# A change to a kernel

A Trainium2 kernel in Tile. Each change is traced through the code before it is run; then its result is given, and at the end why.

## The inputs

From the reference program:

~~~python
kernel_name = 'mk_decoder_preln_d1_seqx_r4_360aa9'
~~~

The reference program's inputs, by name, type and shape:

~~~text
x: float32 [8, 112, 512]
ctx_2048: float32 [8, 375, 512]
L0_attn_Wqkv_w: float32 [1536, 512]
L0_attn_Wqkv_b: float32 [1536]
L0_xattn_ln_w: float32 [512]
L0_xattn_ln_b: float32 [512]
L0_xattn_wq: float32 [2048, 512]
L0_xattn_wq_scale: float32 []
L0_xattn_q_in_scale: float32 [512]
L0_xattn_wqx: float32 [2048, 512]
L0_xattn_wqx_scale: float32 []
L0_xattn_qx_in_scale: float32 [512]
L0_xattn_wk: float32 [1024, 512]
L0_xattn_wk_scale: float32 []
L0_xattn_k_in_scale: float32 [512]
L0_xattn_wv: float32 [1024, 512]
L0_xattn_wv_scale: float32 []
L0_xattn_v_in_scale: float32 [512]
L0_xattn_w_kv_x: float32 [2048, 512]
L0_xattn_qln_w: float32 [128]
L0_xattn_qln_b: float32 [128]
L0_xattn_kln_w: float32 [128]
L0_xattn_kln_b: float32 [128]
L0_xattn_qxln_w: float32 [128]
L0_xattn_qxln_b: float32 [128]
L0_xattn_kxln_w: float32 [128]
L0_xattn_kxln_b: float32 [128]
L0_xattn_wproj: float32 [512, 4096]
L0_xattn_proj_w_scale: float32 []
L0_xattn_proj_in_scale: float32 []
L0_xattn_proj_smooth: float32 [4096]
L0_ffn_w_gate_up: float32 [4096, 512]
L0_ffn_w_proj: float32 [512, 2048]
~~~

## The kernel

This version passes the check below. Parts that the changes do not touch are left out, as marked.

~~~python
from contextlib import ExitStack
import ml_dtypes
import numpy as np
import concourse.bass as bass
import concourse.tile as tile
from concourse import mybir
from concourse._compat import with_exitstack
from concourse.masks import make_causal_mask, make_identity
F32 = mybir.dt.float32
F32R = mybir.dt.float32r
BF = mybir.dt.bfloat16
U16 = mybir.dt.uint16
AF = mybir.ActivationFunctionType
ALU = mybir.AluOpType
AX = mybir.AxisListType
P = 128
B, S, H = 8, 112, 512
HB = B // 2
SH = HB * S
KC = H // P
NT = B * S // P
SC, NJ, CJ = 375, 3, 125
LN_EPS = 1e-5
RMS_EPS = float(2.0**-23)
FF = 2048
CLIP = float(np.float32(ml_dtypes.bfloat16(1e-8)))
ISD = float(P) ** -0.5
V_QKB, V_LNW, V_LNB, V_INS, V_HLN, V_SM, V_SC = 0, 8, 12, 16, 32, 40, 72
NV = 78
# ... lines 30 to 43 left out
):
    nc = tc.nc
    const = ctx.enter_context(tc.tile_pool(name="const", bufs=1))
    xpool = ctx.enter_context(tc.tile_pool(name="x", bufs=1))
    small = ctx.enter_context(tc.tile_pool(name="small", bufs=4))
    psum = ctx.enter_context(tc.tile_pool(name="psum", bufs=4, space=bass.MemoryType.PSUM))
    dram = ctx.enter_context(tc.tile_pool(name="dram", bufs=1, space=bass.MemoryType.DRAM))
    attention = ctx.enter_context(ExitStack())
    q1 = attention.enter_context(tc.tile_pool(name="q1", bufs=1))
    w2 = attention.enter_context(tc.tile_pool(name="w2", bufs=2))
    own = attention.enter_context(ExitStack())
    q3 = own.enter_context(tc.tile_pool(name="q3", bufs=1))
    count = [0]
    def uid(s):
        count[0] += 1
        return f"{s}_{count[0]}"
    def ps():
        return psum.tile([P, 512], F32, tag="ps", name=uid("ps"))
    def pa():
        return psum.tile([P, 512], F32, tag="pa", name=uid("pa"))
    def sm(what, n, bufs=None):
        return small.tile([P, n], F32, tag=f"{what}{n}", name=uid(what), bufs=bufs)
    xs = []
    for t in range(NT):
        xs.append(xpool.tile([P, H], F32, tag=f"x{t}", name=f"x{t}"))
    def load_x(t):
        nc.sync.dma_start(out=xs[t], in_=x[t * P : (t + 1) * P, :])
    for t in range(4):
        load_x(t)
    vec = const.tile([P, NV], F32, tag="vec", name="vec")
    nc.sync.dma_start(out=vec, in_=vecs)
    ident = const.tile([P, P], F32, tag="ident", name="ident")
    make_identity(nc, ident)
    mask = const.tile([S, S], F32, tag="mask", name="mask")
    make_causal_mask(nc, mask, -10000.0)
    expo = const.tile([P, 16], F32, tag="expo", name="expo")
    nc.gpsimd.memset(expo, -0.5)
    ones1 = const.tile([P, 1], F32, tag="ones1", name="ones1")
    nc.gpsimd.memset(ones1, 1.0)
    gones = const.tile([P, P], BF, tag="gones", name="gones")
# ... lines 84 to 86 left out
    rins = const.tile([P, 16], F32, tag="rins", name="rins")
    nc.vector.reciprocal(rins, vec[:, V_INS : V_INS + 16])
    lnw = const.tile([P, 16], F32, tag="lnw", name="lnw")
    lnb = const.tile([P, 16], F32, tag="lnb", name="lnb")
# ... lines 91 to 94 left out
    rsm = const.tile([P, 32], F32, tag="rsm", name="rsm")
    nc.vector.reciprocal(rsm, vec[:, V_SM : V_SM + 32])
    nc.vector.tensor_scalar_mul(rsm[:, 0:16], rsm[:, 0:16], vec[:, V_SC + 2 : V_SC + 3])
    psc = const.tile([P, 1], F32, tag="psc", name="psc")
    nc.vector.tensor_mul(psc, vec[:, V_SC + 5 : V_SC + 6], vec[:, V_SC + 4 : V_SC + 5])
    epsc = const.tile([P, 4], F32, tag="epsc", name="epsc")
# ... lines 101 to 103 left out
    sgn = const.tile([P, 4], F32, tag="sgn", name="sgn")
    nc.vector.tensor_scalar(sgn, vec[:, V_SC : V_SC + 4], 0.0, 2.0, ALU.is_ge, ALU.mult)
    nc.vector.tensor_scalar_add(sgn, sgn, -1.0)
    hln = const.tile([P, 8], F32, tag="hln", name="hln")
# ... lines 108 to 113 left out
    def col(i):
        return vec[:, i : i + 1]
    def hcol(i):
        return hln[:, i : i + 1]
    def power(dst):
        rows, n = dst.shape
        nc.gpsimd.tensor_tensor(dst, dst, expo[:rows, :n], ALU.pow)
    def pieces(t):
        cut = S - 16 * t
        return (t, slice(16 * t, S), slice(0, cut)), (t + 1, slice(0, P - cut), slice(cut, P))
    def batch_pieces(b):
        return [(t, c, r) for t in (b - 1, b) if 0 <= t < NT for i, r, c in pieces(t) if i == b]
    def norm_stats(src, twice=False):
        st = sm("bst", 6)
        nc.vector.bn_stats(st, src)
        mv = sm("lmv", 2, 8)
        nc.vector.bn_aggr(mv, st)
        r = sm("lr", 1, 8)
        if twice:
            nc.gpsimd.tensor_scalar(r, mv[:, 1:2], 1.0 + LN_EPS, LN_EPS**2, ALU.mult, ALU.add)
        else:
            nc.gpsimd.tensor_scalar_add(r, mv[:, 1:2], LN_EPS)
        power(r)
        return mv, r
    def norm_apply(dst, src, mv, r):
        nc.vector.tensor_scalar(dst, src, mv[:, 0:1], r, ALU.subtract, ALU.mult)
    class Heads:
        def __init__(self, what, rows, n):
            self.what, self.rows, self.n, self.at = what, rows, n, 0
            self.mv = small.tile([P, n, 2], F32, tag=what + "mv", name=uid("mv"))
        def stats(self, *parts):
            for a in parts:
                st = sm("bst", 6)
                nc.vector.bn_stats(st[: self.rows], a)
                nc.vector.bn_aggr(self.mv[: self.rows, self.at, :], st[: self.rows])
                self.at += 1
        def powers(self, groups):
            rows, at = self.rows, 0
            self.r = sm(self.what + "r", self.n)
            for m, eps in groups:
                eps = eps if isinstance(eps, float) else eps[:rows]
                cut = slice(at, at + m)
                nc.gpsimd.tensor_scalar_add(self.r[:rows, cut], self.mv[:rows, cut, 1], eps)
                at += m
            power(self.r[:rows])
        def offsets(self):
            rows = self.rows
            self.nm = sm(self.what + "nm", self.n)
            nc.vector.scalar_tensor_tensor(
                self.nm[:rows], self.mv[:rows, :, 0], -1.0, self.r[:rows], ALU.mult, ALU.mult
            )
        def normalise(self, dst, src, i):
            rows = self.rows
            nc.scalar.activation(
                dst, src, AF.Identity, bias=self.nm[:rows, i : i + 1], scale=self.r[:rows, i : i + 1]
            )
    def round_a(y16, n, pool=None, bufs=2):
        pool = pool or w2
        big = pool.tile([P, n], BF, tag="f8m", name=uid("big"), bufs=bufs)
        nc.scalar.activation(big, y16, AF.Abs, scale=2.0**20)
        nc.vector.tensor_scalar(y16, y16, 448.0, -448.0, ALU.min, ALU.max)
        nc.vector.tensor_scalar(big, big, 448.0 * 2.0**20, 1.5 * 2.0**14, ALU.min, ALU.max)
        t = pool.tile([P, n], F32, tag="f8t", name=uid("f8t"), bufs=bufs)
        nc.gpsimd.tensor_tensor(t, y16, big, ALU.add)
        return t, big
    raws, split = {}, {}
    hlpool, hlkv, wpool = [], [], []
    queue = [(0, what, k) for k in range(KC) for what in (0, 1)]
    for s in range(8):
        queue += [(s, 2, k) for k in range(KC)]
        if s < 3:
            queue += [(s + 1, 1, 0), (s + 1, 1, 1), (s + 1, 0, 0), (s + 1, 0, 1)]
            queue += [(s + 1, 0, 2), (s + 1, 0, 3), (s + 1, 1, 2), (s + 1, 1, 3)]
        elif s < 7:
            queue += [(s + 1, 0, k) for k in range(KC)]
    def load_raw():
        if queue:
            s, what, k = queue.pop(0)
            w = wpool[0].tile([P, 512], F32, tag="w", name=uid("w"))
            nc.sync.dma_start(out=w, in_=wattn[s, what, :, k, :])
            raws[s, what, k] = w
    def split_chunk(s, what, k):
        w = raws.pop((s, what, k))
        pool = hlkv[0] if what == 1 else hlpool[0]
        hi = pool.tile([P, 512], F32R, tag="hl", name=uid("hi"))
        lo = pool.tile([P, 512], F32R, tag="hl", name=uid("lo"))
        if what == 2:
            nc.scalar.copy(hi, w)
            nc.gpsimd.tensor_tensor(lo, w, hi.bitcast(F32), ALU.subtract)
        else:
            if what == 0:
                cuts = [(slice(0, 512), 0 if s < 4 else 3)]
            else:
                cuts = [(slice(0, 256), 1), (slice(256, 512), 2)]
            for cut, m in cuts:
                c = col(V_INS + 4 * m + k)
                nc.scalar.activation(hi[:, cut], w[:, cut], AF.Copy, scale=c)
                nc.vector.scalar_tensor_tensor(
                    lo[:, cut], w[:, cut], c, hi[:, cut].bitcast(F32), ALU.mult, ALU.subtract
                )
        split[s, what, k] = hi, lo
        load_raw()
    HALVES = [(h % 32 + 16) % 32 for h in range(32)]
    gap = ExitStack()
    s0 = gap.enter_context(tc.tile_pool(name="s0", bufs=2))
    xq = [q3.tile([P, KC, B * S], F32R, tag=f"xq{m}", name=f"xq{m}") for m in range(3)]
    xq.append(q1.tile([P, KC, B * S], BF, tag="xq3", name="xq3"))
    normed_x, stats_x = {}, {}
    def normed_stats(t):
        stats_x[t] = norm_stats(xs[t], True)
    def normed_apply(t):
        h = s0.tile([P, H], F32, tag="h", name=uid("h"), bufs=4)
        norm_apply(h, xs[t], *stats_x.pop(t))
        normed_x[t] = h
    qtiles = [(half, k, m) for half in range(2) for k in range(KC) for m in range(4)]
    QT = (range(0, 3), range(3, NT))
    qstate = {}
    def quantise_turn(half, k):
        tp = ps()
        for i, t in enumerate(QT[half]):
            nc.tensor.transpose(
                tp[:, i * P : (i + 1) * P], normed_x[t][:, k * P : (k + 1) * P], ident
            )
        qstate["tp", half, k] = tp
    def quantise(n):
        for _ in range(n):
            t = qstate["next"] = qstate.get("next", -1) + 1
            if t < len(qtiles):
                half, k, m = qtiles[t]
                w = P * len(QT[half])
                if m == 0:
                    if ("tp", half, k) not in qstate:
                        quantise_turn(half, k)
                    qstate["ln"] = qstate.pop(("tp", half, k))[:, :w]
                elif m == 2 and k < KC - 1:
                    quantise_turn(half, k + 1)
                y = qstate["y", t] = s0.tile([P, w], BF, tag="y", name=uid("y"), bufs=3)
                at = slice(4 * m + k, 4 * m + k + 1)
                nc.scalar.activation(
                    y, qstate["ln"], AF.Identity, bias=lnb[:, at], scale=lnw[:, at]
                )
            if 0 <= t - 1 < len(qtiles):
                y = qstate.pop(("y", t - 1))
                qstate["r", t - 1] = round_a(y, y.shape[1], s0, 3)
            if 0 <= t - 3 < len(qtiles):
                half, k, m = qtiles[t - 3]
                tokens = slice(QT[half][0] * P, (QT[half][-1] + 1) * P)
                nc.vector.tensor_tensor(
                    xq[m][:, k, tokens], *qstate.pop(("r", t - 3)), ALU.subtract
                )
    with ExitStack() as st:
        a1 = st.enter_context(tc.tile_pool(name="a1", bufs=1, side="right"))
        first = ExitStack()
        a0 = first.enter_context(tc.tile_pool(name="a0", bufs=2, side="right"))
        def load_qkv(src, pool, bufs):
            ws = []
            for k in range(KC):
                w = pool.tile([P, 512], F32, tag="w", name=uid("w"), bufs=bufs)
                nc.sync.dma_start(out=w, in_=src[:, k, :])
                ws.append(w)
            return ws
        w_qk = [load_qkv(wqkv[i], a0, 8) for i in range(2)]
        tab = a1.tile([P, 4, S], F32, tag="tab", name="tab")
        nc.sync.dma_start(out=tab, in_=rope)
        for t in range(4, NT):
            load_x(t)
        w_v = load_qkv(wqkv[2], a1, 4)
        vb = a1.tile([S, H], F32, tag="vb", name="vb")
        nc.sync.dma_start(out=vb, in_=vbias.partition_broadcast(S))
        hT = a1.tile([P, KC, B * S], F32, tag="hT", name="hT")
        lns, hs = {}, {}
        def ln_apply(t):
            h = s0.tile([P, H], F32, tag="h", name=uid("h"), bufs=4)
            norm_apply(h, xs[t], *lns.pop(t))
            hs[t] = h
        def transposed(tiles):
            n, tps = len(tiles) * P, [ps() for _ in range(KC)]
            for i, t in enumerate(tiles):
                for k in range(KC):
                    nc.tensor.transpose(
                        tps[k][:, i * P : (i + 1) * P], hs[t][:, k * P : (k + 1) * P], ident
                    )
            for k in range(KC):
                nc.scalar.copy(hT[:, k, tiles[0] * P : tiles[0] * P + n], tps[k][:, :n])
        qk = {}
        def project_qk(half, oc):
            pq = pa()
            for k in range(KC):
                nc.tensor.matmul(
                    pq[:, :SH],
                    lhsT=w_qk[oc // 4][k][:, (oc % 4) * P : (oc % 4 + 1) * P],
                    rhs=hT[:, k, half * SH : (half + 1) * SH],
                    start=(k == 0),
                    stop=(k == KC - 1),
                )
            qb = a0.tile([P, HB, S], F32, tag="qb", name=uid("qb"))
            nc.scalar.activation(
                qb.rearrange("p b s -> p (b s)"), pq[:, :SH], AF.Identity, bias=col(V_QKB + oc)
            )
            sw = a0.tile([P, HB, S], F32, tag="sw", name=uid("sw"))
            nc.vector.stream_shuffle(
                sw.rearrange("p b s -> p (b s)"), qb.rearrange("p b s -> p (b s)"), HALVES
            )
            t = 2 * (oc // 4)
            c = tab[:, t : t + 1, :].to_broadcast([P, HB, S])
            s = tab[:, t + 1 : t + 2, :].to_broadcast([P, HB, S])
            d = a1.tile([P, HB, S], F32, tag=f"qk{half}_{oc}", name=f"qk{half}_{oc}")
            nc.gpsimd.tensor_tensor(qb, qb, c, ALU.mult)
            nc.vector.tensor_tensor(sw, sw, s, ALU.mult)
            nc.gpsimd.tensor_tensor(d, qb, sw, ALU.add)
            qk[half, oc] = d
        def values(b):
            pv = ps()
            for k in range(KC):
                nc.tensor.matmul(
                    pv[:S, :],
                    lhsT=hT[:, k, b * S : (b + 1) * S],
                    rhs=w_v[k],
                    start=(k == 0),
                    stop=(k == KC - 1),
                )
            v = a2.tile([S, 16, 33], F32, tag="v", name=uid("v"), bufs=3)
            nc.gpsimd.memset(v[:, :, 32:33], 1.0)
            nc.vector.tensor_tensor(
                v[:, :, 0:32],
                pv[:S, :].rearrange("p (h d) -> p h d", d=32),
                vb.rearrange("p (h d) -> p h d", d=32),
                ALU.add,
            )
            return v
        def scores(b):
            half, i = divmod(b, HB)
            banks = [pa() for _ in range(4)]
            for oc in range(4):
                for r in range(4):
                    rows = slice(32 * r, 32 * r + 32)
                    nc.tensor.matmul(
                        banks[r][:S, oc * S : (oc + 1) * S],
                        lhsT=qk[half, oc][rows, i, :],
                        rhs=qk[half, 4 + oc][rows, i, :],
                        start=True,
                        stop=True,
                    )
            return banks
        def softmaxed(banks):
            ps_ = []
            for r in range(4):
                p = a2.tile([S, 4, S], F32, tag="p", name=uid("p"), bufs=5)
                nc.vector.tensor_tensor(
                    p,
                    banks[r][:S, :SH].rearrange("p (h t) -> p h t", t=S),
                    mask.rearrange("p (o t) -> p o t", o=1).to_broadcast([S, 4, S]),
                    ALU.add,
                )
                nm = sm("amx", 4)
                nc.vector.tensor_reduce(nm[:S], p, AX.X, ALU.max, negate=True)
                nc.gpsimd.tensor_tensor(
                    p, p, nm[:S].rearrange("p (h o) -> p h o", o=1).to_broadcast([S, 4, S]), ALU.add
                )
                nc.scalar.activation(p, p, AF.Exp)
                ps_.append(p)
            return ps_
        def turned(ps_):
            pts = []
            for r in range(4):
                tp = ps()
                for oc in range(4):
                    nc.tensor.transpose(
                        tp[:S, oc * S : (oc + 1) * S], ps_[r][:, oc, :], ident[:S, :S]
                    )
                pt = a2.tile([S, 4, S], F32, tag="pt", name=uid("pt"), bufs=4)
                nc.scalar.copy(pt, tp[:S, :SH].rearrange("p (h t) -> p h t", t=S))
                pts.append(pt)
            return pts
        ots = {}
        def attended(b, v, pts):
            o = a2.tile([S, 16, 32], F32, tag="o", name=uid("o"))
            for g in range(2):
                po = ps()
                for j in range(8):
                    h = 8 * g + j
                    nc.tensor.matmul(
                        po[:S, 33 * j : 33 * j + 33],
                        lhsT=pts[h % 4][:, h // 4, :],
                        rhs=v[:, h, :],
                        start=True,
                        stop=True,
                    )
                po3 = po[:S, : 8 * 33].rearrange("p (h d) -> p h d", d=33)
                ri = sm("ari", 8)
                ri3 = ri[:S].rearrange("p (h o) -> p h o", o=1)
                nc.vector.reciprocal(ri3, po3[:, :, 32:33])
                nc.vector.tensor_tensor(
                    o[:, 8 * g : 8 * g + 8, :], po3[:, :, 0:32], ri3.to_broadcast([S, 8, 32]), ALU.mult
                )
            for t, rows, cut in batch_pieces(b):
                if t not in ots:
                    ots[t] = a2.tile([P, H], F32, tag="ot", name=uid("ot"))
                nc.sync.dma_start(out=ots[t][rows, :], in_=o[cut, :, :].rearrange("p h d -> p (h d)"))
        def added(t):
            nc.gpsimd.tensor_tensor(xs[t], xs[t], ots.pop(t), ALU.add)
        for t in range(4):
            lns[t] = norm_stats(xs[t])
        for t in range(4):
            ln_apply(t)
        transposed(range(4))
        for i, oc in enumerate((0, 4, 1, 5, 2, 6, 3, 7)):
            project_qk(0, oc)
            if i == 1:
                for t in range(4, NT):
                    lns[t] = norm_stats(xs[t])
            elif i == 2:
                for t in range(4, NT):
                    ln_apply(t)
            elif i == 3:
                transposed(range(4, NT))
        for oc in (0, 4, 1, 5, 2, 6, 3, 7):
            project_qk(1, oc)
        first.close()
        a2 = st.enter_context(tc.tile_pool(name="a2", bufs=2, side="right"))
        va, pr, pt = {}, {}, {}
        for b in range(B + 2):
            if b < B:
                va[b] = values(b)
            if b >= 2:
                attended(b - 2, va.pop(b - 2), pt.pop(b - 2))
            if b < B:
                banks = scores(b)
            if 0 <= b - 1 < B:
                pt[b - 1] = turned(pr.pop(b - 1))
            if b < B:
                pr[b] = softmaxed(banks)
            if b >= 3:
                added(b - 3)
                normed_stats(b - 3)
                if b - 3 <= 3:
                    normed_apply(b - 3)
            if b >= 6:
                quantise(4)
    hlpool.append(attention.enter_context(tc.tile_pool(name="hl", bufs=24, side="right")))
    wpool.append(attention.enter_context(tc.tile_pool(name="w", bufs=7, side="right")))
    drained = attention.enter_context(ExitStack())
    s2 = drained.enter_context(tc.tile_pool(name="s2", bufs=2, side="right"))
    hlkv.append(own.enter_context(tc.tile_pool(name="hlkv", bufs=12, side="right")))
    for _ in range(7):
        load_raw()
    for t in range(4, NT):
        normed_apply(t)
    for k in range(KC):
        split_chunk(0, 0, k)
        split_chunk(0, 1, k)
        quantise(5 if k == 3 else 4)
    quantise(2)
    gap.close()
    def both(out_, lhsT, parts, cut, first, last):
        for i, part in enumerate(parts):
            nc.tensor.matmul(
                out_, lhsT=lhsT, rhs=part[:, cut], start=first and i == 0, stop=last and i == 1
            )
    def project_q(u, lhsT):
        u.pq = pa()
        for k in range(KC):
            both(u.pq, lhsT(k), split[u.s, 0, k], slice(0, 512), k == 0, k == KC - 1)
    stats3 = {}
    def project_out(u):
        if u.b == 0:
            return
        t, po = u.b - 1, ps()
        for j in range(4):
            both(po, u.cq[:, j * P : (j + 1) * P], split[u.s, 2, j], slice(0, 512), j == 0, j == 3)
        nc.vector.scalar_tensor_tensor(xs[t], po, psc, xs[t], ALU.mult, ALU.add)
        if u.s == 7:
            stats3[t] = norm_stats(xs[t])
    qTs, kTs, ys_ = {}, {}, {}
    def turn_q(u, ln, pool):
        if u.b == NT:
            return
        tp = ps()
        for j in range(4):
            nc.tensor.transpose(tp[:, j * P : (j + 1) * P], u.q[:, j * P : (j + 1) * P], ident)
        tp3 = tp.rearrange("p (j c) -> p j c", c=P)
        for b, rows, cut in pieces(u.b):
            if (u.s, b) not in qTs:
                qTs[u.s, b] = pool.tile([P, 4, S], F32, tag="qT", name=uid("qT"), bufs=2)
            nc.scalar.activation(
                qTs[u.s, b][:, :, rows], tp3[:, :, cut], AF.Identity, bias=hcol(ln + 1), scale=hcol(ln)
            )
    def weigh(u):
        ri = sm("ri", 4)
        nc.vector.reciprocal(ri[:S], u.sums[:S])
        bc = ri[:S].rearrange("p (h o) -> p h o", o=1).to_broadcast([S, 4, u.p.shape[2]])
        nc.gpsimd.tensor_tensor(u.p, u.p, bc, ALU.mult)
    def smoothed(u, po):
        po3 = po[:, :SH].rearrange("p (h s) -> p h s", s=S)
        r = rsm[:, 4 * u.s : 4 * u.s + 4].rearrange("p (h o) -> p h o", o=1)
        for t, rows, cut in batch_pieces(u.b):
            if (u.s, t) not in ys_:
                ys_[u.s, t] = w2.tile([P, 4, P], BF, tag="f8y", name=uid("y"), bufs=3)
            nc.vector.tensor_tensor(
                ys_[u.s, t][:, :, rows], po3[:, :, cut],
                r.to_broadcast([P, 4, cut.stop - cut.start]), ALU.mult,
            )
    def rounded(u):
        if u.b == 0:
            return
        t, big = round_a(ys_.pop((u.s, u.b - 1)).rearrange("p h s -> p (h s)"), 4 * P)
        u.cq = w2.tile([P, 4 * P], F32R, tag="cq", name=uid("cq"))
        nc.gpsimd.tensor_tensor(u.cq, t, big, ALU.subtract)
    class Unit:
        def __init__(self, i, s, b):
            self.i, self.s, self.b, self.at = i, s, b, 0
    class Own(Unit):
        stages = (("normed", 1), ("turn", 1), ("score", 2), ("weigh", 2), ("turn_p", 3))
        stages += (("attend", 3), ("rounded", 4), ("out", 5))
        def project(self, g):
            tile_ = self.b < NT
            tokens = slice(self.b * P, (self.b + 1) * P)
            if tile_:
                project_q(self, lambda k: xq[0][:, k, tokens])
            advance("rounded", g)
            advance("normed", g)
            if tile_:
                heads = self.heads = Heads("own", P, 6)
                heads.stats(*[self.pq[:, j * P : (j + 1) * P] for j in range(4)])
            advance("score", g)
            advance("turn_p", g)
            advance("out", g)
            self.pkv = pa()
            for m in (0, 1) if tile_ else (1,):
                rows, n = (tokens, P) if m == 0 else (slice(self.b * S, (self.b + 1) * S), S)
                cut = slice(m * 256, (m + 1) * 256)
                for k in range(KC):
                    both(
                        self.pkv[:n, cut], xq[1 + m][:, k, rows], split[self.s, 1, k], cut,
                        k == 0, k == KC - 1,
                    )
            if tile_:
                heads.stats(*[self.pkv[:, j * P : (j + 1) * P] for j in range(2)])
                heads.powers([(4, epsc[:, 0:1]), (2, epsc[:, 1:2])])
            advance("weigh", g)
            advance("attend", g)
            advance("turn", g)
            own_background(self.s, self.b)
        def normed(self):
            self.v = s2.tile([S, 256], F32, tag="v", name=uid("v"), bufs=3)
            if self.b < NT:
                self.heads.offsets()
                self.q = s2.tile([P, 512], F32, tag="q", name=uid("q"))
                self.k = s2.tile([P, 256], F32, tag="k", name=uid("k"))
                for j in range(4):
                    cut = slice(j * P, (j + 1) * P)
                    self.heads.normalise(self.q[:, cut], self.pq[:, cut], j)
                for j in range(2):
                    cut = slice(j * P, (j + 1) * P)
                    self.heads.normalise(self.k[:, cut], self.pkv[:, cut], 4 + j)
            nc.scalar.copy(self.v, self.pkv[:S, 256:512])
        def turn(self):
            turn_q(self, 0, s2)
            if self.b == NT:
                return
            tp = ps()
            for j in range(2):
                nc.tensor.transpose(tp[:, j * P : (j + 1) * P], self.k[:, j * P : (j + 1) * P], ident)
            tp3 = tp[:, : 2 * P].rearrange("p (j c) -> p j c", c=P)
            for b, rows, cut in pieces(self.b):
                if (self.s, b) not in kTs:
                    kTs[self.s, b] = s2.tile([P, 2, S], F32, tag="kT", name=uid("kT"), bufs=2)
                nc.vector.tensor_scalar(
                    kTs[self.s, b][:, :, rows], tp3[:, :, cut], hcol(2), hcol(3), ALU.mult, ALU.add
                )
        def score(self):
            pp = ps()
            qT, kT = qTs.pop((self.s, self.b)), kTs.pop((self.s, self.b))
            for j in range(4):
                nc.tensor.matmul(
# ... lines 589 to 591 left out
            self.pp = pp
            self.nmax = sm("mx", 4)
            nc.vector.tensor_reduce(
                self.nmax[:S], pp[:S, :SH].rearrange("p (h t) -> p h t", t=S), AX.X, ALU.max, negate=True
            )
        def weigh(self):
            self.p = s2.tile([S, 4, S], F32, tag="p", name=uid("p"), bufs=1)
            self.sums = sm("sum", 4)
            for j in range(4):
                nc.scalar.activation(
                    self.p[:, j, :], self.pp[:S, j * S : (j + 1) * S], AF.Exp,
                    bias=self.nmax[:S, j : j + 1], accum_out=self.sums[:S, j : j + 1],
                )
            weigh(self)
        def turn_p(self):
            tp = ps()
            for j in range(4):
                nc.tensor.transpose(tp[:S, j * S : (j + 1) * S], self.p[:, j, :], ident[:S, :S])
            self.pT = s2.tile([S, SH], F32, tag="pT", name=uid("pT"), bufs=1)
            nc.scalar.copy(self.pT, tp[:S, :SH])
        def attend(self):
            po = ps()
            for g in range(2):
                cut = slice(g * 2 * S, (g + 1) * 2 * S)
                nc.tensor.matmul(
                    po[:, cut], lhsT=self.v[:, g * P : (g + 1) * P], rhs=self.pT[:, cut],
                    start=True, stop=True,
                )
            smoothed(self, po)
    class Context(Unit):
        stages = (("normed", 1), ("turn", 1), ("score", 1), ("weigh", 2), ("turn_p", 2))
        stages += (("attend", 2), ("rounded", 2), ("out", 3))
        def project(self, g):
            load_ct(g + 1)
            ct, tile_ = cts.pop(g), self.b < NT
            if tile_:
                xqx = xqxs.pop(g)
                project_q(self, lambda k: xqx[:, k, :])
            advance("normed", g)
            advance("weigh", g)
            if tile_:
                qn = self.qn = Heads("cq", P, 4)
                qn.stats(*[self.pq[:, j * P : (j + 1) * P] for j in range(4)])
                qn.powers([(4, epsc[:, 3:4])])
            advance("out", g)
            kn = self.kn = Heads("ckv", CJ, 6)
            self.pkvs = []
            def keys(j):
                pkv = pa()
                for k in range(KC):
                    nc.tensor.matmul(
                        pkv[:CJ, :],
                        lhsT=ct[:, k, j * CJ : (j + 1) * CJ],
                        rhs=wx[self.s, k],
                        start=(k == 0),
                        stop=(k == KC - 1),
                    )
                self.pkvs.append(pkv)
            def stats(j):
                kn.stats(*[self.pkvs[j][:CJ, i * P : (i + 1) * P] for i in range(2)])
            background("mid", g, 0)
            keys(0)
            if tile_:
                qn.offsets()
                self.q = c2.tile([P, 512], F32, tag="q", name=uid("q"))
                for j in range(4):
                    qn.normalise(self.q[:, j * P : (j + 1) * P], self.pq[:, j * P : (j + 1) * P], j)
            stats(0)
            background("out", g, 0)
            advance("turn_p", g)
            background("mid", g, 1)
            keys(1)
            context_splits(self.s, self.b)
            for turn in range(2):
                background("store", g, turn)
                background("load", g, turn)
                background("in", g, turn)
            stats(1)
            background("out", g, 1)
            advance("attend", g)
            advance("turn", g)
            advance("rounded", g)
            keys(2)
            expand_q(g + 1)
            stats(2)
            kn.powers([(6, LN_EPS)])
            advance("score", g)
        def normed(self):
            self.kn.offsets()
            self.k = c2.tile([CJ, NJ, 256], F32, tag="k", name=uid("k"), bufs=1)
            self.v = c2.tile([CJ, NJ, 256], F32, tag="v", name=uid("v"))
            for j in range(NJ):
                for i in range(2):
                    cut = slice(i * P, (i + 1) * P)
                    self.kn.normalise(self.k[:, j, cut], self.pkvs[j][:CJ, cut], 2 * j + i)
                nc.scalar.copy(self.v[:, j, :], self.pkvs[j][:CJ, 256:512])
        def turn(self):
            turn_q(self, 4, c2)
            self.kT = c2.tile([P, 2, SC], F32, tag="kT", name=uid("kT"), bufs=1)
            for g in range(2):
                tp = ps()
                for j in range(NJ):
                    nc.tensor.transpose(
                        tp[:, j * CJ : (j + 1) * CJ],
                        self.k[:, j, g * P : (g + 1) * P],
                        ident[:CJ, :CJ],
                    )
                nc.vector.tensor_scalar(
                    self.kT[:, g, :], tp[:, :SC], hcol(6), hcol(7), ALU.mult, ALU.add
                )
        def score(self):
            self.p = c2.tile([S, 4, SC], F32, tag="p", name=uid("p"), bufs=1)
            self.sums = sm("sum", 4)
            qT = qTs.pop((self.s, self.b))
            for j in range(4):
                pp = ps()
# ... lines 708 to 713 left out
                )
                nm = sm("cmx", 1)
                nc.vector.tensor_reduce(nm[:S], pp[:S, :SC], AX.X, ALU.max, negate=True)
                nc.scalar.activation(
                    self.p[:, j, :], pp[:S, :SC], AF.Exp, bias=nm[:S], accum_out=self.sums[:S, j : j + 1]
                )
        def weigh(self):
            weigh(self)
        def turn_p(self):
            self.pT = c2.tile([CJ, NJ, SH], F32, tag="pT", name=uid("pT"), bufs=1)
            for j in range(NJ):
                tp = ps()
                for h in range(4):
                    nc.tensor.transpose(
                        tp[:CJ, h * S : (h + 1) * S],
                        self.p[:, h, j * CJ : (j + 1) * CJ],
                        ident[:S, :S],
                    )
                nc.scalar.copy(self.pT[:, j, :], tp[:CJ, :SH])
# ... lines 733 to 749 left out
    live = []
    def advance(stage, g):
        for u in live:
            if u.at < len(u.stages) and u.stages[u.at][0] == stage and u.i + u.stages[u.at][1] <= g:
                getattr(u, stage)()
                u.at += 1
    def own_background(s, b):
        if b < 4:
            split_chunk(s, 2, b)
        if s < 3 and b in (4, 5):
            split_chunk(s + 1, 1, b - 4)
        if b >= 5:
            split_chunk(s + 1, 0, b - 5)
        if b == 7:
            split_chunk(s + 1, 0, 3)
            if s < 3:
                split_chunk(s + 1, 1, 2)
                split_chunk(s + 1, 1, 3)
    NU = FF // 256
    done, chunks = {}, []
    for u in range(NU):
        for name in [("gu", u)] + ([("down", u // 2)] if u % 2 else []):
            done[name] = dram.tile([P, 4, 512], BF, tag=f"{name[0]}{name[1]}", name=uid("done"))
            chunks += [(name, k) for k in range(4)]
    tpool, tern = [], {}
    def tern_load(c):
        (what, i), k = chunks[c]
        w = tpool[0].tile([P, 512], F32, tag="tr", name=uid("tr"), bufs=4)
        nc.sync.dma_start(out=w, in_=(wgu if what == "gu" else wdown)[i, :, k, :])
        tern[c] = w
    def tern_in(c):
        w = tern.pop(c)
        wh = tpool[0].tile([P, 512], BF, tag="tw", name=uid("tw"), bufs=6)
        nc.scalar.activation(wh, w, AF.Copy, scale=0.5)
        aw = tpool[0].tile([P, 512], BF, tag="ta", name=uid("ta"), bufs=4)
        nc.scalar.activation(aw, w, AF.Abs)
        tern[c] = wh, aw
    def tern_mid(c):
# ... lines 788 to 790 left out
        g = tpool[0].tile([P, 512], BF, tag="tg", name=uid("tg"), bufs=2)
        nc.vector.tensor_scalar_max(g, pg, CLIP / 2.0)
        th = tpool[0].tile([P, 512], BF, tag="th", name=uid("th"), bufs=6)
# ... lines 794 to 800 left out
    def tern_out(c):
        wh, th = tern.pop(c)
        nc.gpsimd.tensor_tensor(th, th, wh, ALU.subtract)
        nc.gpsimd.tensor_tensor(th, th, wh, ALU.add)
        tern[c] = th
    def tern_store(c):
        name, k = chunks[c]
        nc.sync.dma_start(out=done[name][:, k, :], in_=tern.pop(c))
    def context_splits(s, b):
        if b < 3:
            split_chunk(s, 2, b)
            if b == 2:
                split_chunk(s, 2, 3)
        elif b >= 4 and s < 7:
            split_chunk(s + 1, 0, b - 4)
            if b == 4:
                load_wx(s + 1)
    def background(stage, g, turn):
        run, lag = {
            "load": (tern_load, -2), "in": (tern_in, -1), "mid": (tern_mid, 0),
            "out": (tern_out, 1), "store": (tern_store, 2),
        }[stage]
        c = 2 * (g - 4 * B - 7 - lag) + turn
        if 0 <= c < len(chunks):
            run(c)
    cts, xqxs, wx = {}, {}, {}
    def load_ct(i):
        if i < len(units):
            t = c1.tile([P, KC, SC], F32, tag="ct", name=uid("ct"), bufs=2)
            nc.sync.dma_start(out=t, in_=ctxT[units[i].b])
            cts[i] = t
    def load_wx(s):
        for k in range(KC):
            w = c1.tile([P, 512], F32, tag="wx", name=uid("wx"), bufs=8)
            nc.sync.dma_start(out=w, in_=wattn[s, 1, :, k, :])
            wx[s, k] = w
    def expand_q(i):
        if i < len(units) and units[i].b < NT:
            b = units[i].b
            t = c2.tile([P, KC, P], F32R, tag="xqx", name=uid("xqx"))
            nc.scalar.copy(t, xq[3][:, :, b * P : (b + 1) * P])
            xqxs[i] = t
    for u in units:
        if u.i == 4 * B:
            own.close()
            c1 = attention.enter_context(tc.tile_pool(name="c1", bufs=1))
            c2 = attention.enter_context(tc.tile_pool(name="c2", bufs=2))
            load_wx(4)
            load_ct(u.i)
            expand_q(u.i)
        elif u.i == 4 * B + 5:
            drained.close()
            tpool.append(attention.enter_context(tc.tile_pool(name="tern", bufs=1)))
        live = [v for v in live if v.at < len(v.stages)]
        u.project(u.i)
        live.append(u)
    g = len(units)
    while live:
        for stage in ("normed", "weigh", "out", "turn_p", "attend", "turn", "rounded", "score"):
            advance(stage, g)
        for turn in range(2):
            background("store", g, turn)
        live = [v for v in live if v.at < len(v.stages)]
        g += 1
    attention.close()
    f1 = ctx.enter_context(tc.tile_pool(name="f1", bufs=1))
    f2 = ctx.enter_context(tc.tile_pool(name="f2", bufs=2))
    halves, wfs = {}, {}
    def load_half(what, i):
        t = f2.tile([P, 4, 512], BF, tag="wh", name=uid("wh"), bufs=4)
        nc.sync.dma_start(out=t, in_=done[what, i])
        halves[what, i] = t
    def expand_w(what, i):
        d = f2.tile([P, 4, 512], F32R, tag=f"wf_{what}", name=uid("wf"))
        t = halves.pop((what, i))
        if what == "gu":
            nc.scalar.activation(d, t, AF.Copy, scale=2.0)
        else:
            nc.gpsimd.tensor_scalar_mul(d, t, 2.0)
        wfs[what, i] = d
    for name in (("gu", 0), ("gu", 1), ("down", 0)):
        load_half(*name)
    expand_w("gu", 0)
    hT = [f1.tile([P, KC, B * S], F32R, tag=f"h3T{m}", name=f"h3T{m}") for m in range(2)]
    CUTS = slice(0, 4 * P), slice(4 * P, NT * P)
    for cols in CUTS:
        n, tps = cols.stop - cols.start, [ps() for _ in range(KC)]
        for i in range(n // P):
            t = cols.start // P + i
            h = f2.tile([P, H], F32, tag="h", name=uid("h"), bufs=4)
            norm_apply(h, xs[t], *stats3[t])
            for k in range(KC):
                nc.tensor.transpose(tps[k][:, i * P : (i + 1) * P], h[:, k * P : (k + 1) * P], ident)
        for k in range(KC):
            nc.scalar.copy(hT[0][:, k, cols], tps[k][:, :n])
# ... lines 896 to 900 left out
    sq = f1.tile([P, B * S], F32, tag="sq", name="sq")
    ys = [f1.tile([P, H], F32, tag=f"y{t}", name=f"y{t}") for t in range(NT)]
    hid = None
    parted, downs = [], []
    def part():
        if not parted:
            return
        d, at, cols, first = parted.pop()
        nc.scalar.copy(at[0], d)
        nc.vector.tensor_tensor(at[1], d, at[0].bitcast(F32), ALU.subtract)
        if first:
            nc.scalar.activation(sq[:, cols], d, AF.Square)
        else:
            s2_ = f2.tile([P, cols.stop - cols.start], F32, tag="s2", name=uid("s2"))
            nc.scalar.activation(s2_, d, AF.Square)
            nc.gpsimd.tensor_tensor(sq[:, cols], sq[:, cols], s2_, ALU.add)
    def down(c, hid, last):
        wd = wfs.pop(("down", c))
        if last:
# ... lines 920 to 947 left out
    for u in range(NU):
        wcur = wfs.pop(("gu", u))
        if u % 2 == 0:
            hid = [f2.tile([P, 4, B * S], F32R, tag=f"hid{m}", name=uid("hid")) for m in range(2)]
# ... lines 952 to 955 left out
        for blk in range(2):
            for cols in CUTS:
                pair, n = [], cols.stop - cols.start
                d = f2.tile([P, n], F32, tag="sg", name=uid("sg"), bufs=3)
# ... lines 960 to 987 left out
def kernel(**inputs):
# ... lines 989 to 991 left out
    def X(name):
        return a["L0_xattn_" + name]
    def columns(v):
        return v.reshape(-1, P).T
    def by_input(w):
        return w.reshape(-1, 512, KC, P).transpose(0, 3, 2, 1)
    def by_output(w):
        return w.reshape(512, -1, 4, P).transpose(1, 3, 2, 0)
    def beside(k, v):
        return np.concatenate([k.reshape(-1, 256, 512), v.reshape(-1, 256, 512)], 1).reshape(-1, 512)
# ... lines 1002 to 1024 left out
    c, s = np.tile(np.concatenate([cos, cos]), (4, 1)), np.tile(np.concatenate([-sin, sin]), (4, 1))
# ... lines 1026 to 1040 left out
    for name, v in arrays.items():
        v = np.ascontiguousarray(v)
        sent[f"in_{name}"] = v
        args.append(
            nc.dram_tensor(f"in_{name}", v.shape, mybir.dt.from_np(v.dtype), kind="ExternalInput").ap()
        )
    out = nc.dram_tensor("out_0", (B, S, H), F32, kind="ExternalOutput").ap()
    rows = out.rearrange("b s h -> (b s) h")
# ... lines 1049 to 1053 left out
~~~

## The check

Each version is built for the chip and then run in the instruction-level simulator with its race detector on. The run must end, and the outputs must be finite and agree with the reference within bounds. A version can fail by a data race, a semaphore race, a deadlock, NaN or inf, wrong values, a read of memory that it has not written, or a refusal by the build. The simulator fills memory that was never written with NaN and refuses most reads of bytes that still belong to an earlier tile. Tile gives a tile its slot at its first write; tiles of one tag take their slots in the order in which the code first writes them, while other ready work may be reordered; a deadlock over slots is found when the kernel is built.

## Change 1, to the kernel above

~~~diff
--- before.py
+++ after.py
@@ -155,13 +155,10 @@
                 cut = slice(at, at + m)
                 nc.gpsimd.tensor_scalar_add(self.r[:rows, cut], self.mv[:rows, cut, 1], eps)
                 at += m
+            self.nm = sm(self.what + "nm", self.n)
+            nc.gpsimd.tensor_scalar_mul(self.nm[:rows], self.mv[:rows, :, 0], -1.0)
             power(self.r[:rows])
-        def offsets(self):
-            rows = self.rows
-            self.nm = sm(self.what + "nm", self.n)
-            nc.vector.scalar_tensor_tensor(
-                self.nm[:rows], self.mv[:rows, :, 0], -1.0, self.r[:rows], ALU.mult, ALU.mult
-            )
+            nc.gpsimd.tensor_tensor(self.nm[:rows], self.nm[:rows], self.r[:rows], ALU.mult)
         def normalise(self, dst, src, i):
             rows = self.rows
             nc.scalar.activation(
@@ -169,16 +166,15 @@
             )
     def round_a(y16, n, pool=None, bufs=2):
         pool = pool or w2
+        nc.vector.tensor_scalar(y16, y16, 448.0, -448.0, ALU.min, ALU.max)
         big = pool.tile([P, n], BF, tag="f8m", name=uid("big"), bufs=bufs)
-        nc.scalar.activation(big, y16, AF.Abs, scale=2.0**20)
-        nc.vector.tensor_scalar(y16, y16, 448.0, -448.0, ALU.min, ALU.max)
-        nc.vector.tensor_scalar(big, big, 448.0 * 2.0**20, 1.5 * 2.0**14, ALU.min, ALU.max)
+        nc.vector.tensor_scalar(big, y16, 2.0**20, 1.5 * 2.0**14, ALU.mult, ALU.abs_max)
         t = pool.tile([P, n], F32, tag="f8t", name=uid("f8t"), bufs=bufs)
         nc.gpsimd.tensor_tensor(t, y16, big, ALU.add)
         return t, big
     raws, split = {}, {}
     hlpool, hlkv, wpool = [], [], []
-    queue = [(0, what, k) for k in range(KC) for what in (0, 1)]
+    queue = [(0, what, k) for what in (0, 1) for k in range(KC)]
     for s in range(8):
         queue += [(s, 2, k) for k in range(KC)]
         if s < 3:
@@ -225,28 +221,31 @@
         h = s0.tile([P, H], F32, tag="h", name=uid("h"), bufs=4)
         norm_apply(h, xs[t], *stats_x.pop(t))
         normed_x[t] = h
-    qtiles = [(half, k, m) for half in range(2) for k in range(KC) for m in range(4)]
+    qgroups = [(0, k, (0, 1, 2, 3)) for k in range(KC)] + [(1, k, (0, 1, 2)) for k in range(KC)]
+    qgroups += [(1, k, (3,)) for k in range(KC)]
+    qtiles = [(i, half, k, m) for i, (half, k, ms) in enumerate(qgroups) for m in ms]
     QT = (range(0, 3), range(3, NT))
     qstate = {}
-    def quantise_turn(half, k):
+    def quantise_turn(i):
+        half, k, _ = qgroups[i]
         tp = ps()
-        for i, t in enumerate(QT[half]):
+        for i_, t in enumerate(QT[half]):
             nc.tensor.transpose(
-                tp[:, i * P : (i + 1) * P], normed_x[t][:, k * P : (k + 1) * P], ident
+                tp[:, i_ * P : (i_ + 1) * P], normed_x[t][:, k * P : (k + 1) * P], ident
             )
-        qstate["tp", half, k] = tp
+        qstate["tp", i] = tp
     def quantise(n):
         for _ in range(n):
             t = qstate["next"] = qstate.get("next", -1) + 1
             if t < len(qtiles):
-                half, k, m = qtiles[t]
+                i, half, k, m = qtiles[t]
                 w = P * len(QT[half])
-                if m == 0:
-                    if ("tp", half, k) not in qstate:
-                        quantise_turn(half, k)
-                    qstate["ln"] = qstate.pop(("tp", half, k))[:, :w]
-                elif m == 2 and k < KC - 1:
-                    quantise_turn(half, k + 1)
+                if m == qgroups[i][2][0]:
+                    if ("tp", i) not in qstate:
+                        quantise_turn(i)
+                    qstate["ln"] = qstate.pop(("tp", i))[:, :w]
+                if m == qgroups[i][2][-1] and i + 1 < len(qgroups) and qgroups[i + 1][0] == half:
+                    quantise_turn(i + 1)
                 y = qstate["y", t] = s0.tile([P, w], BF, tag="y", name=uid("y"), bufs=3)
                 at = slice(4 * m + k, 4 * m + k + 1)
                 nc.scalar.activation(
@@ -256,7 +255,7 @@
                 y = qstate.pop(("y", t - 1))
                 qstate["r", t - 1] = round_a(y, y.shape[1], s0, 3)
             if 0 <= t - 3 < len(qtiles):
-                half, k, m = qtiles[t - 3]
+                _, half, k, m = qtiles[t - 3]
                 tokens = slice(QT[half][0] * P, (QT[half][-1] + 1) * P)
                 nc.vector.tensor_tensor(
                     xq[m][:, k, tokens], *qstate.pop(("r", t - 3)), ALU.subtract
@@ -264,6 +263,8 @@
     with ExitStack() as st:
         a1 = st.enter_context(tc.tile_pool(name="a1", bufs=1, side="right"))
         first = ExitStack()
+        second = ExitStack()
+        a2 = second.enter_context(tc.tile_pool(name="a2", bufs=2))
         a0 = first.enter_context(tc.tile_pool(name="a0", bufs=2, side="right"))
         def load_qkv(src, pool, bufs):
             ws = []
@@ -317,7 +318,7 @@
             t = 2 * (oc // 4)
             c = tab[:, t : t + 1, :].to_broadcast([P, HB, S])
             s = tab[:, t + 1 : t + 2, :].to_broadcast([P, HB, S])
-            d = a1.tile([P, HB, S], F32, tag=f"qk{half}_{oc}", name=f"qk{half}_{oc}")
+            d = a1.tile([P, HB, S], F32, tag=f"qk{oc}", name=uid("qk"))
             nc.gpsimd.tensor_tensor(qb, qb, c, ALU.mult)
             nc.vector.tensor_tensor(sw, sw, s, ALU.mult)
             nc.gpsimd.tensor_tensor(d, qb, sw, ALU.add)
@@ -410,8 +411,6 @@
                 if t not in ots:
                     ots[t] = a2.tile([P, H], F32, tag="ot", name=uid("ot"))
                 nc.sync.dma_start(out=ots[t][rows, :], in_=o[cut, :, :].rearrange("p h d -> p (h d)"))
-        def added(t):
-            nc.gpsimd.tensor_tensor(xs[t], xs[t], ots.pop(t), ALU.add)
         for t in range(4):
             lns[t] = norm_stats(xs[t])
         for t in range(4):
@@ -427,44 +426,58 @@
                     ln_apply(t)
             elif i == 3:
                 transposed(range(4, NT))
-        for oc in (0, 4, 1, 5, 2, 6, 3, 7):
+        va, pr, pt = {}, {}, {}
+        def joined(t):
+            nc.gpsimd.tensor_tensor(xs[t], xs[t], ots.pop(t), ALU.add)
+            normed_stats(t)
+            normed_apply(t)
+        def batch(b, last):
+            least = b // HB * HB if b < B else HB
+            if b < last:
+                va[b] = values(b)
+            if b - 2 >= least:
+                attended(b - 2, va.pop(b - 2), pt.pop(b - 2))
+            if b < last:
+                banks = scores(b)
+            if least <= b - 1 < last:
+                pt[b - 1] = turned(pr.pop(b - 1))
+            if b < last:
+                pr[b] = softmaxed(banks)
+        for b in range(HB):
+            batch(b, HB)
+        for i, oc in enumerate((0, 4, 1, 5, 2, 6, 3, 7)):
             project_qk(1, oc)
+            if i == 0:
+                pt[HB - 1] = turned(pr.pop(HB - 1))
+                joined(0)
+            elif i in (1, 2):
+                attended(i + 1, va.pop(i + 1), pt.pop(i + 1))
+            elif i in (3, 4):
+                joined(i - 2)
+            else:
+                quantise(2)
         first.close()
-        a2 = st.enter_context(tc.tile_pool(name="a2", bufs=2, side="right"))
-        va, pr, pt = {}, {}, {}
-        for b in range(B + 2):
-            if b < B:
-                va[b] = values(b)
-            if b >= 2:
-                attended(b - 2, va.pop(b - 2), pt.pop(b - 2))
-            if b < B:
-                banks = scores(b)
-            if 0 <= b - 1 < B:
-                pt[b - 1] = turned(pr.pop(b - 1))
-            if b < B:
-                pr[b] = softmaxed(banks)
-            if b >= 3:
-                added(b - 3)
-                normed_stats(b - 3)
-                if b - 3 <= 3:
-                    normed_apply(b - 3)
+        for b in range(HB, B):
+            batch(b, B)
+            quantise(3 if b < 6 else 2)
             if b >= 6:
-                quantise(4)
+                joined(b - 3)
     hlpool.append(attention.enter_context(tc.tile_pool(name="hl", bufs=24, side="right")))
     wpool.append(attention.enter_context(tc.tile_pool(name="w", bufs=7, side="right")))
+    for _ in range(7):
+        load_raw()
+    for b in range(B, B + 2):
+        batch(b, B)
+        for k in range(2):
+            split_chunk(0, 0, 2 * (b - B) + k)
+        joined(b - 3)
+    second.close()
     drained = attention.enter_context(ExitStack())
     s2 = drained.enter_context(tc.tile_pool(name="s2", bufs=2, side="right"))
     hlkv.append(own.enter_context(tc.tile_pool(name="hlkv", bufs=12, side="right")))
-    for _ in range(7):
-        load_raw()
-    for t in range(4, NT):
-        normed_apply(t)
     for k in range(KC):
-        split_chunk(0, 0, k)
         split_chunk(0, 1, k)
-        quantise(5 if k == 3 else 4)
-    quantise(2)
-    gap.close()
+        quantise(1)
     def both(out_, lhsT, parts, cut, first, last):
         for i, part in enumerate(parts):
             nc.tensor.matmul(
@@ -557,7 +570,6 @@
         def normed(self):
             self.v = s2.tile([S, 256], F32, tag="v", name=uid("v"), bufs=3)
             if self.b < NT:
-                self.heads.offsets()
                 self.q = s2.tile([P, 512], F32, tag="q", name=uid("q"))
                 self.k = s2.tile([P, 256], F32, tag="k", name=uid("k"))
                 for j in range(4):
@@ -652,7 +664,6 @@
             background("mid", g, 0)
             keys(0)
             if tile_:
-                qn.offsets()
                 self.q = c2.tile([P, 512], F32, tag="q", name=uid("q"))
                 for j in range(4):
                     qn.normalise(self.q[:, j * P : (j + 1) * P], self.pq[:, j * P : (j + 1) * P], j)
@@ -677,7 +688,6 @@
             kn.powers([(6, LN_EPS)])
             advance("score", g)
         def normed(self):
-            self.kn.offsets()
             self.k = c2.tile([CJ, NJ, 256], F32, tag="k", name=uid("k"), bufs=1)
             self.v = c2.tile([CJ, NJ, 256], F32, tag="v", name=uid("v"))
             for j in range(NJ):
@@ -851,9 +861,12 @@
         elif u.i == 4 * B + 5:
             drained.close()
             tpool.append(attention.enter_context(tc.tile_pool(name="tern", bufs=1)))
+        elif u.i == B:
+            gap.close()
         live = [v for v in live if v.at < len(v.stages)]
         u.project(u.i)
         live.append(u)
+        quantise((4, 4, 3, 2, 2, 2, 2)[u.i] if u.i < 7 else 0)
     g = len(units)
     while live:
         for stage in ("normed", "weigh", "out", "turn_p", "attend", "turn", "rounded", "score"):
~~~

### Trace

**Step 1. Hunks, in order.**
- `Heads.powers` now allocates `nm` and fills it on GpSimd; `offsets` is removed (`small` tags `ownnm6`, `cqnm4`, `ckvnm6`).
- `round_a`: the clip comes first, and `big` comes from one `ALU.mult, ALU.abs_max` instruction.
- `queue`: for s=0, all `what` 0 loads precede `what` 1.
- `qgroups`/`qtiles`/`quantise_turn`: half 1 is split into m 0..2, then m 3. PSUM tag `ps`, `s0` tags `y`, `f8m`, `f8t`.
- Pool `a2` opens earlier, on the left, in stack `second`.
- `qk` tags become `qk{oc}`, one slot for both halves.
- Attention becomes `batch`, `joined`, and two half loops, with `project_qk(1, oc)` between. Tags `pt`, `p`, `v`, `o`, `ot`, `ps`, `pa`.
- The loads and the `what` 0 splits of s=0 move into the tail; some `quantise` calls move into the unit loop, after `u.project`; `gap.close()` moves to `u.i == B`.
- Three `offsets()` calls go.

**Step 2. `nm`.** Is it written before `normalise` reads it? `powers` runs `tensor_scalar_mul(self.nm[:rows], self.mv[:rows, :, 0], -1.0)` and then multiplies by `r`. In every class `powers` precedes `normalise`. The operands are SBUF, legal for GpSimd, and Tile orders the dependent Pool instructions. The value is -mean·r as before.

**Step 3. `round_a`.** With y clipped to ±448, |y|·2^20 cannot exceed 448·2^20, so the dropped `min` is implied. `abs_max` with a positive constant gives max(|y|·2^20, 1.5·2^14). A power-of-two scale of bf16 is exact, so the numbers stay the same.

**Step 4. Load order.** The first seven loads are (0,0,0..3), (0,1,0..2). Splitting (0,0,0) loads (0,1,3), into the `w` slot just read. Splits follow as (0,0,0..3), then (0,1,0..3); every `raws.pop` finds its key.

**Step 5. Quantise counts.** There are 16+12+4 = 32 tiles, so 35 calls finish t-3 = 31. Calls: 3·2 = 6, then 3+3+2+2 = 10 (16 in all), then 4 (20), then units 4, 4, 3, 2, 2 (35). Half 0 is t = 0..15; it starts at i=5, after `joined(0)`, `(1)`, `(2)`. Half 1 starts at t=16, after `joined(6)` at b=9. Unit 3 is the first to read tokens from 384 on; 31 calls precede it, so t-3 = 27 is stored, which is the last m 0..2 tile. `xq` is complete where read. `gap.close()` at unit 8 follows the last call.

**Step 6. Space.** Does the late period fit? `x` 14336, `q1` 7168, `w2` 13312, `q3` 43008, `s0` 20480 give 98304 bytes; `hl` 49152, `w` 14336, `hlkv` 24576, `s2` 18176 give 106240. The sum is 204544 against about 212992, leaving 8448 for `const` (about 2 KB) and `small` (a few KB). The same pools were open together before, since the old `gap.close()` followed them. In the early period `a2` adds about 30656 to 98304, with `a1` about 41000 and `a0` 23552: near 193.5 KB. No overflow shows; part of `const` is left out.

**Step 7. `qk{oc}`.** The second-half write waits for the first-half tile, whose readers are `scores(0..3)`, all earlier in the code. `scores(3)` needs only `pa` banks, released by `softmaxed`. No cycle from this tag.

**Step 8. `ot`, two slots.** `attended(3)` at i=2 first writes `ots[3]` while `ots[1]` awaits `joined(1)` at i=3. That is three lifetimes in code order. Is it circular? `joined(1)` needs the DMAs of `attended(1)` and `attended(2)` and `xs[1]`; nothing in it needs `ots[3]`. The add is on GpSimd and the first write of `ots[3]` is an `nc.sync` DMA, so the add can go first. This place alone closes.

**Step 9. `pt`, four slots.** `turned` takes four per batch: `tag="pt", name=uid("pt"), bufs=4`. First half by hand:
- b=0: values, scores, softmaxed(0).
- b=1: `pt[0] = turned`, four slots taken.
- b=2: `attended(0)` frees four; then `pt[1]`.
- b=3: `attended(1)` frees four; then `pt[2]` takes all four; `softmaxed(3)`.
- i=0: `project_qk(1, 0)`, then `pt[HB - 1] = turned(pr.pop(HB - 1))`, so `pt[3]` asks for four slots while `pt[2]` holds all four.
- i=1: `attended(i + 1, ...)` is `attended(2)`, the last reader of `pt[2]`, after `turned(3)`.

In the earlier loop `attended(b - 2)` always stood before `turned(b - 1)`, so at most four were live. Now eight are.

**Step 10. Can `attended(2)` be moved ahead, as in step 8?** `turned(3)` does, for each r, `tp = ps()`, four transposes into it, then `nc.scalar.copy(pt, tp...)`. The `ps` tag has four slots (`psum` has `bufs=4`). The transposes need only `pr[3]`, but each `tp` is released only by its copy, which cannot write until a `pt` slot is free. So `tp` r=0..3 hold all four `ps` slots.

`attended(2)` begins each g with `po = ps()`, whose first matmul is that tile's first write. It is the fifth `ps` tile after `turned(3)` starts, and tiles of one tag get their first writes in code order, so `po` cannot overtake the four `tp`. It waits for a `tp` to be released; that needs a copy; that needs a `pt` slot; that needs `attended(2)` to finish both g, since each g reads `pts[h % 4]` for all four r. The circle closes.

**Step 11. Any escape?** Could one `pt` slot come free early? The g=1 matmuls of `attended(2)` read all four `pts`, and even g=0 cannot begin without `po`. Could `ps` have a fifth slot? `ps` has four, and `pa` is another tag. Could `joined(0)` at i=0 release anything? It touches only `xs`, `ots[0]`, `h` and statistics. The first-half hT transposes are already copied out, and `quantise` first runs at i=5. Nothing outside the circle frees either tag.

**Step 12. Remaining places.** For b=4..7, `batch` keeps `attended` before `turned`, and for b=8, 9 `batch` uses only `a2` and `const`, so closing `a1` there is harmless. `v` (3) and `p` (5) free in order: `attended(0)` precedes `values(3)`, and `turned(3)` precedes `softmaxed(4)`. `h` (4): `normed_x[4]` comes after the last half-0 turn.

**Step 13. Weighing.** The arithmetic, quantise order, weight loads and space close by count. The `pt`/`ps` circle at i=0 and i=1 follows from the code's order and the slot counts on every schedule that keeps first writes of a tag in order. It would be met when slots are assigned during the build, before any simulated value. The forecast is a deadlock over slots.

Verdict before the run: it deadlocks (chance of passing: 4 in 100).

### Result

The version deadlocked.

~~~text
DeadlockException: Deadlock detected!
Tile pt_178_768 (needed by I-769, InstTensorCopy from kernel.py::386) is waiting for a slot of tag 'pt' of pool 'a2' (bufs=4); all of that tag's slots are held by pt_158_703, pt_160_710, pt_162_717, pt_164_724.
Tile ps_194_815 (needed by I-816, InstMatmult from kernel.py::396) is waiting for a slot of tag 'ps' of pool 'psum' (bufs=4); all of that tag's slots are held by ps_177_763, ps_179_770, ps_181_777, ps_183_784.
If the tiles on a line above must be live at the same time, raise bufs= for their tag or give some of them another tag.
  line 1062, in kernel: with tile.TileContext(nc) as tc:
~~~

## Trying a fix

Steps 9 to 11 found it: pt_178_768 is the first copy of `turned(3)`, held off by the four `pt` tiles of batch 2, and ps_194_815 is the first `po` of `attended(2)`, behind that turn's four `ps` tiles. A repair must put `attended(2)` before `turned(3)`.

~~~diff
--- before.py
+++ after.py
@@ -449,11 +449,14 @@
             project_qk(1, oc)
             if i == 0:
+                joined(0)
+                attended(2, va.pop(2), pt.pop(2))
+            elif i == 1:
                 pt[HB - 1] = turned(pr.pop(HB - 1))
-                joined(0)
-            elif i in (1, 2):
-                attended(i + 1, va.pop(i + 1), pt.pop(i + 1))
-            elif i in (3, 4):
-                joined(i - 2)
-            else:
+                joined(1)
+            elif i == 2:
+                attended(3, va.pop(3), pt.pop(3))
+            elif i == 3:
+                joined(2)
+            elif i > 4:
                 quantise(2)
         first.close()
~~~

The last reads of batch 2's four `pt` tiles now stand before `turned(3)`, so its copies can drain the `ps` tiles. `joined(0)` precedes the first write of `ots[2]`, and `joined(1)` that of `ots[3]`, so `ot` needs two slots in code order. The 35 quantise calls and the pools stay unchanged. The remaining risk is a second slot circle or a wrong value hidden by the first deadlock; the counts of `h`, `v`, `p` and `qk` close, which favours a pass. Chance of passing: 86 in 100.

The patched version was refused by the build.

~~~text
DOES NOT COMPILE: (TensorScalarPtr: I-952)Source Kernel "kernel:"File "kernel.py",line 171 [INTERNAL_ERROR] [NCC_IXCG864] ISA check failed
 6# 0x00005613EF80D59B in bin/walrus_driver
[cut]
~~~

### A second try, on top of the first

The first try's slot circle is gone: the build got past slot assignment, and code generation now refuses an instruction that the deadlock hid. The message names a TensorScalarPtr, I-952, at line 171, with NCC_IXCG864, "ISA check failed"; the rest is cut. Counting from the hunk heads, line 171 is the `nc.vector.tensor_scalar(big, y16, 2.0**20, 1.5 * 2.0**14, ALU.mult, ALU.abs_max)` that the change put into `round_a`. No printed line of the kernel before the change uses `ALU.abs_max`, whereas `mult`, `min` and `max` passed there, so that operation, or its place behind `mult`, is the likely objection. A repair must supply max(|y|·2^20, 1.5·2^14) from accepted operations. The `AF.Abs` activation with its scale, then a maximum, does so; the clip can stay first and the implied `min` stay dropped.

~~~diff
--- before.py
+++ after.py
@@ -169,5 +169,6 @@
         nc.vector.tensor_scalar(y16, y16, 448.0, -448.0, ALU.min, ALU.max)
         big = pool.tile([P, n], BF, tag="f8m", name=uid("big"), bufs=bufs)
-        nc.vector.tensor_scalar(big, y16, 2.0**20, 1.5 * 2.0**14, ALU.mult, ALU.abs_max)
+        nc.scalar.activation(big, y16, AF.Abs, scale=2.0**20)
+        nc.vector.tensor_scalar_max(big, big, 1.5 * 2.0**14)
         t = pool.tile([P, n], F32, tag="f8t", name=uid("f8t"), bufs=bufs)
         nc.gpsimd.tensor_tensor(t, y16, big, ALU.add)
~~~

The activation is the one that passed before the change, and `tensor_scalar_max` already serves `tern_mid`. Since y is clipped to 448 first, `big` cannot exceed 448·2^20, and scaling bf16 by a power of two is exact, so the values match the old ones. Tags and slot counts do not change, though one more instruction per rounding shifts the schedule. The open risk is a fault that only the simulator shows, since no version of the change has reached it in a printed result. Chance of passing: 88 in 100.

The patched version passed the check.

The pass confirms the two patches together; the first alone was refused, the second was not run alone, and the patched version was not run on a chip. They cure the slot circle and the refusal, and give up the single-instruction `big`, with `AF.Abs` back. Which part of that instruction the build refused stays open. "must put `attended(2)` before `turned(3)`" is too strong: the message also offers more `bufs`. "The 35 quantise calls" are 39, the last four idle.

## Why change 1 failed

The deciding rule is stated in the check: a slot is taken at first write, and first writes of one tag keep code order. The original loop was protected because `attended(b - 2, ...)` stood before `turned`.

The second fault has another rule: each instruction must also pass the build's ISA check, which comes after slots are assigned. Right arithmetic does not make an instruction legal. Before the change, `round_a` took its magnitude from an `AF.Abs` activation.

On a chip. The build stops while the instructions are being ordered, so no program exists and nothing reaches a chip.

The trace in hindsight. The forecast of a deadlock was right, and steps 9 and 10 decided it.

Step 12 is false in "uses only `a2` and `const`": at b = 8 and 9 `attended` also takes `ps()` and `sm("ari", 8)`, and `turned` takes `ps()` at b = 8. No `a1` tile is read there, so closing `a1` is still harmless.

The byte counts recompute: 204544 in the late period, 30656 for `a2`. Step 5 stops its list of calls at the fifth unit: the 35th call, at unit 4, finishes the 32 tiles, but the tuple `(4, 4, 3, 2, 2, 2, 2)` makes 39 calls in all, and the last four do nothing.

The trace named no second fault. Step 3 weighed only the numbers of the `ALU.mult, ALU.abs_max` instruction, and the build refused that instruction once the deadlock was gone. The values it would compute were never run; the patched version, without it, passed.

To carry over. When work in Tile is moved or a pipelined loop is unrolled by hand, check whether the last reader of a full tag still precedes the next producer in code order. Where it does not, ask whether that reader can run without anything that is held back behind the producer. It cannot where it must wait for a slot of a second tag such as `ps`, all of whose slots the producer's unfinished work holds. Check a newly used operation for legality as well as for its arithmetic.
